# A change to a kernel

A Trainium2 kernel in raw Bass. Each change is traced through the code before it is run; then its result is given, and at the end why.

## The inputs

From the reference program:

~~~python
kernel_name = 'mk_gnn_preln_d4_gnn_r8_bb0fb2'
~~~

The reference program's inputs, by name, type and shape:

~~~text
x: float32 [6250, 128]
src: int32 [100000]
dst: int32 [100000]
edge_attr_128: float32 [100000, 128]
L0_gnn_W: float32 [128, 128]
L0_gnn_att_src: float32 [128]
L0_gnn_att_dst: float32 [128]
L0_gnn_bias: float32 [128]
L1_gnn_Wq: float32 [4, 128, 128]
L1_gnn_Wk: float32 [4, 128, 128]
L1_gnn_gamma: float32 [512]
L1_gnn_beta: float32 [512]
L1_gnn_Wr: float32 [512, 128]
L1_gnn_br: float32 [512]
L1_gnn_Wo: float32 [128, 512]
L1_gnn_bo: float32 [128]
L2_gnn_W_node: float32 [128, 128]
L2_gnn_b_node: float32 [128]
L2_gnn_W_e1: float32 [128, 128]
L2_gnn_b_e1: float32 [128]
L2_gnn_W_e2: float32 [128, 128]
L2_gnn_b_e2: float32 [128]
L2_gnn_W_fc1: float32 [128, 128]
L2_gnn_b_fc1: float32 [128]
L2_gnn_W_fc2: float32 [128, 128]
L2_gnn_b_fc2: float32 [128]
L3_gnn_W1: float32 [128, 256]
L3_gnn_b1: float32 [256]
L3_gnn_W2: float32 [256, 128]
L3_gnn_b2: float32 [128]
~~~

## The kernel

This version passes the check below. Parts that the changes do not touch are left out, as marked.

~~~python
from contextlib import ExitStack
import numpy as np
import concourse.bass as bass
from concourse import mybir
P = 128
C = 8
RING = 4
RING0 = 16
SHARED = 8
RING1 = 10
ROUND, GATHERED = 5, 3
IN_SETUP, IN_TABLES, IN_MAXIMA = 14, 30, 20
# ... lines 13 to 16 left out
HEADS = 4
# ... lines 18 to 39 left out
    def __init__(self, eng, sem, before=0):
        self.eng, self.sem, self.before, self.n = eng, sem, before, 0
# ... lines 42 to 74 left out
    T, NP, N = k.T, k.NP, k.N
    with ExitStack() as ctx:
        sb = lambda n, s, d: ctx.enter_context(nc.sbuf_tensor(n, s, d))
        sem = lambda n: new_semaphore(nc, m, n)
# ... lines 79 to 89 left out
        chain = sem("su_chain")
# ... lines 91 to 93 left out
            def _(sp):
                sp.dma_start(dst_i[:], k.dram["dst_tl"]).then_inc(loaded, 16)
                sp.dma_start(first_i[:], k.dram["dst_first"].partition_broadcast(P)).then_inc(loaded, 16)
                sp.dma_start(last_i[:], k.dram["dst_last"].partition_broadcast(P)).then_inc(loaded, 16)
                sp.dma_start(lo_i[:], k.dram["src_el_t"]).then_inc(loaded, 16)
                sp.dma_start(hi_i[:], k.dram["src_el"]).then_inc(loaded, 16)
                sp.wait_ge(lo_ready, 1)
                sp.dma_start(k.dram["lo_dram"].rearrange("(p t) -> p t", p=P), lo_b[:]).then_inc(stored, 16)
                sp.wait_ge(stored, 16)
                sp.wait_ge(loaded, 80)
            @block.gpsimd
            def _(pool):
                pool.wait_ge(early.idx_loaded, 16)
                gather_straight(pool, k, m, early, k.table[0], 0, IN_SETUP)
# ... lines 108 to 149 left out
    edges = [k.NG * n // 4 for n in range(5)]
# ... lines 151 to 153 left out
def load_x(sp, k, m, x_from, x_loaded):
    for n, (first, last) in enumerate(slabs(k)):
        cols = slice(first * G4, last * G4)
        sp.dma_start(m.x[:, cols, :], x_from.rearrange("(n p) d -> p n d", p=P)[:, cols, :]).then_inc(x_loaded[n], 16)
# ... lines 158 to 168 left out
    NB, NG = k.NB, k.NG
# ... lines 170 to 173 left out
        sb = lambda n, s, d=F32: ctx.enter_context(nc.sbuf_tensor(name + n, s, d))
        sem = lambda n: new_semaphore(nc, m, name + n)
        ps = lambda n: ctx.enter_context(nc.psum_tensor(name + n, [P, 512], F32))
        mv, rstd, shift = sb("mv", [P, NB, 2]), sb("rstd", [P, NB]), sb("shift", [P, NB])
        h = [m.rows[r][:, G4:2 * G4, :] for r in range(4)]
        t_ps = [ps(f"t_ps{b}") for b in range(2)]
        chain, var_ready, std_ready, shift_ready = sem("chain"), sem("var_ready"), sem("std_ready"), sem("shift_ready")
        h_scalar, h_vector, h_raw, t_ready, t_free = sem("h_scalar"), sem("h_vector"), sem("h_raw"), sem("t_ready"), sem("t_free")
        stored = [sem(f"stored{r}") for r in range(4)]
        x_loaded = [sem(f"x_loaded{n}") for n in range(len(slabs(k)))]
# ... lines 184 to 247 left out
                def _(pool):
                    make_constants(pool, m, constants_chain, constants)
# ... lines 250 to 326 left out
    NG, NB = k.NG, k.NB
    with ExitStack() as ctx:
        sb = lambda n, s, d: ctx.enter_context(nc.sbuf_tensor("at_" + n, s, d))
        sem = lambda n: new_semaphore(nc, m, "at_" + n)
        ps = lambda n: ctx.enter_context(nc.psum_tensor("at_" + n, [P, 512], F32))
        wT = sb("wT", [P, P], F32)
        att = sb("att", [P, 2], F32)
        row = sb("row", [1, k.NP], F32)
# ... lines 335 to 339 left out
        copied, moved, chain, turned_ready = sem("copied"), sem("moved"), sem("chain"), sem("turned_ready")
        with nc.Block() as block:
            @block.sync
            def _(sp):
                sp.dma_start(wT[:], k.dram["W0T"]).then_inc(loaded, 16)
                sp.dma_start(att[:, 0:1], k.dram["att_src"].unsqueeze(1)).then_inc(loaded, 16)
                sp.dma_start(att[:, 1:2], k.dram["att_dst"].unsqueeze(1)).then_inc(loaded, 16)
                sp.wait_ge(copied, NG)
                sp.dma_start(k.dram["as_dram"].unsqueeze(0), row[:]).then_inc(moved, 16)
                sp.wait_ge(moved, 16)
                sp.dma_start(a[:], k.dram["as_dram"].rearrange("(b n) -> b n", n=P)).then_inc(moved, 16)
                sp.wait_ge(moved, 32)
            @block.gpsimd
            def _(pool):
                gather_straight(pool, k, m, early, k.table[0], IN_SETUP, IN_TABLES)
# ... lines 355 to 369 left out
            def _(act):
                for g in range(NG):
                    act.wait_ge(spread_ready, g + 1)
                    act.activation(ad[:, g * GN:(g + 1) * GN], d_ps[g % 2][:], ACT.Copy).then_inc(spread, 1)
# ... lines 374 to 391 left out
def lookup_phase(nc, k, m, s_el, early):
    NB, T = k.NB, k.T
# ... lines 394 to 396 left out
        sb = lambda n, s, d: ctx.enter_context(nc.sbuf_tensor("lu_" + n, s, d))
        sem = lambda n: new_semaphore(nc, m, "lu_" + n)
# ... lines 399 to 410 left out
            def _(sp):
                for t, d in ((m.dst_here, "dst_el"), (m.dst_beside[:, 0, :], "dst_before"), (m.dst_beside[:, 1, :], "dst_after")):
                    sp.dma_start(t[:] if d == "dst_el" else t, k.dram[d]).then_inc(early.dst_loaded, 16)
                def load(at):
                    sp.wait_ge(place_free, at.n + 1)
                    sp.dma_start(place[at.r][:], place_rows[:, ds(at.n * (L * P), L * P)]).then_inc(place_ready[at.r], 16)
                skewed(sp, steps, Item, [(0, load)])
            @block.gpsimd
            def _(pool):
                pool.sem_inc(masked_ready, 2)
                for n in range(steps):
                    pool.wait_ge(masked_ready, n + 1)
                    pool.tensor_tensor(away[n % 2][:], m.iota_f[:, 0:NB].unsqueeze(1).to_broadcast([P, L, NB]),
                                       m.src_hi[:, n * L:(n + 1) * L].unsqueeze(2).to_broadcast([P, L, NB]),
                                       ALU.subtract).then_inc(away_ready, 1)
                    gather_straight(pool, k, m, early, k.table[0], IN_SETUP + IN_TABLES + n, 1)
# ... lines 427 to 448 left out
            def _(pe):
                def product(at):
                    pe.wait_ge(onehot_ready, at.n + 1)
                    pe.wait_ge(masked_ready, at.n + 1)
                    for q in range(L):
                        for part in range(3):
                            ins = pe.matmul(block_ps[at.b][:, q, 0:NB], onehot[at.b][:, q * P:(q + 1) * P],
                                            m.as_part[:, part, :], start=(part == 0), stop=(part == 2))
                    ins.then_inc(block_ready, 1)
                skewed(pe, steps, Item, [(0, product)])
def segment_max_phase(nc, k, m, s_el, early):
    T = k.T
    TB, TAIL = T // P, T % P
    with ExitStack() as ctx:
        sb = lambda n, s, d: ctx.enter_context(nc.sbuf_tensor("sg_" + n, s, d))
        sem = lambda n: new_semaphore(nc, m, "sg_" + n)
# ... lines 465 to 474 left out
        t_ps = [[ctx.enter_context(nc.psum_tensor(f"sg_t_ps{n}_{half}", [P, 512], F32)) for half in range(2)] for n in range(3)]
        chain, cols_ready, lines_ready = sem("chain"), sem("cols_ready"), sem("lines_ready")
# ... lines 477 to 496 left out
            def _(pool):
                gather_straight(pool, k, m, early, k.table[0], IN_SETUP + IN_TABLES + T // (2 * C), IN_MAXIMA)
# ... lines 499 to 517 left out
            def _(act):
                for n in range(3):
                    act.wait_ge(turned, 2 * n + 2)
                    act.activation(m.tl[:, n, GN:T], t_ps[n][1][:, 0:T - GN], ACT.Copy).then_inc(taken, 1)
# ... lines 522 to 619 left out
    _, values = nc.values_load_multi_w_load_instructions(
        table[0:1, ds(chunk * C, C)], engines=(eng.engine,), min_val=0, max_val=k.N - 1 if most is None else most,
        skip_runtime_bounds_check_because="setup_phase bounds the bases, and takes this path only where the others fit")
# ... lines 623 to 631 left out
PARTS = 4
# ... lines 633 to 644 left out
    parts = len(landed)
# ... lines 646 to 658 left out
    early = Names()
    early.gathered = [[nc.alloc_semaphore(f"{name}gathered{r}_{q}") for q in range(PARTS)] for r in range(RING1)]
    early.idx_ready = nc.alloc_semaphore(name + "idx_ready")
    early.idx_seen = nc.alloc_semaphore(name + "idx_seen")
    early.all = sum(early.gathered, []) + [early.idx_ready, early.idx_seen]
    return early
def early_rows(nc, name, rows, begun):
    early = Names()
    early.rows, early.begun = rows, begun
    early.gathered = [[nc.alloc_semaphore(f"{name}gathered{r}_{q}") for q in range(2)] for r in range(len(rows))]
    early.idx_loaded, early.dst_loaded = nc.alloc_semaphore(name + "idx_loaded"), nc.alloc_semaphore(name + "dst_loaded")
    early.all = sum(early.gathered, []) + [early.idx_loaded, early.dst_loaded]
# ... lines 671 to 784 left out
def edge_resources(nc, m, ctx, name, onehots=2, early=None, onehot_width=CW):
    sb = lambda n, s, d: ctx.enter_context(nc.sbuf_tensor(name + n, s, d))
    sem = lambda n: new_semaphore(nc, m, name + n)
    s = Names()
    s.early = early
# ... lines 790 to 797 left out
    s.chain = sem("chain")
    return s, sb, sem
def onehot_view(s, wide, b):
    W = CW if wide else W_NARROW
# ... lines 802 to 806 left out
def onehot_of(v, m, s, chunk, w, b):
    W = W_NARROW if w is None else CW
# ... lines 809 to 816 left out
def attention_edges(nc, k, m, acc, ad, early):
    STEPS = C + 7
    with ExitStack() as ctx:
        s, sb, sem = edge_resources(nc, m, ctx, "e0_", early=early, onehot_width=W_NARROW)
# ... lines 821 to 833 left out
        with nc.Block() as block:
            @block.gpsimd
            def _(pool):
                gather_straight(pool, k, m, early, k.table[0], early.begun, len(s.rows) * C)
                both_paths(pool, m, lambda wide: gather_by_window(pool, k, m, s, k.table[0]) if wide
                           else gather_long_ring(pool, k, m, s, k.table[0]))
            @block.scalar
            def _(act):
                def p_of(at):
                    n, chunk, w, b = at.n, at.chunk, at.w, at.b
                    act.wait_ge(diff_ready, n + 1)
                    act.activation(pl[b][:, :, 0], diff[:], ACT.Exp).then_inc(p_ready, 1)
                clear_by_scalar(act, m, acc[:, 1, :]).then_inc(cleared, 1)
                both_paths(act, m, lambda wide: over_chunks(act, k, wide, p_of, RING if wide else len(s.rows)))
            @block.vector
            def _(v):
# ... lines 850 to 854 left out
                def path(wide):
                    W = CW if wide else W_NARROW
# ... lines 857 to 895 left out
            def _(pe):
                def path(wide):
                    W = CW if wide else W_NARROW
# ... lines 899 to 924 left out
    count, rest = rounds_of(k)
# ... lines 926 to 936 left out
def mixed_sum_edges(nc, k, m, name, table):
    NB, NC = k.NB, k.NC
# ... lines 939 to 943 left out
    rounds, rest = rounds_of(k)
# ... lines 945 to 947 left out
        sb = lambda n, s, d: ctx.enter_context(nc.sbuf_tensor(name + n, s, d))
        sem = lambda n: new_semaphore(nc, m, name + n)
        ps = lambda n, s: ctx.enter_context(nc.psum_tensor(name + n, s, F32))
        s = Names()
        acc = m.hT
        s.early, s.onehot_wide = None, None
# ... lines 954 to 984 left out
            def _(sp):
                sp.wait_ge(number_ready, 2)
                sp.dma_start(whole, table.rearrange("(n p) d -> p n d", p=P)).then_inc(whole_loaded, 16)
                sp.wait_ge(whole_loaded, 16)
# ... lines 989 to 1226 left out
def filter_edges(nc, k, m, acc):
    E = C * P
    SETUP = 15
    with ExitStack() as ctx:
        s, sb, sem = edge_resources(nc, m, ctx, "e2_")
# ... lines 1232 to 1255 left out
        with nc.Block() as block:
            @block.sync
            def _(sp):
                for t, d in ((w1, k.dram["We1T"]), (w2, k.dram["We2T"]), (b1, k.dram["b_e1"].unsqueeze(1)),
                             (b2, k.dram["b_e2"].partition_broadcast(3))):
                    sp.dma_start(t[:], d).then_inc(consts, 16)
                def load(at):
                    sp.wait_ge(z1_ready, at.n + 1)
                    sp.dma_start(edge[at.b][:], k.dram["edge_T"][:, ds(at.chunk * E, E)]).then_inc(edge_ready[at.b], 16)
                both_paths(sp, m, lambda wide: over_chunks(sp, k, wide, load))
                sp.wait_ge(consts, 64)
            @block.gpsimd
            def _(pool):
                both_paths(pool, m, lambda wide: gather_program(pool, k, m, s, k.table[2], wide))
            @block.tensor
            def _(pe):
# ... lines 1272 to 1276 left out
                def path(wide):
                    W = CW if wide else W_NARROW
                    def first_product(at):
                        pe.wait_ge(edge_ready[at.b], 16 * (at.pair + 1))
                        pe.wait_ge(z1_free, at.n + 1)
                        for half in range(2):
                            cols = slice(half * 512, (half + 1) * 512)
                            ins = pe.matmul(z1[:, cols], w1[:], edge[at.b][:, cols], start=True, stop=True)
                        ins.then_inc(z1_ready, 1)
                    def second_product(at):
# ... lines 1287 to 1291 left out
                        for t in range(C):
                            cols = slice(t * P, (t + 1) * P)
# ... lines 1294 to 1377 left out
def softmax_edges(nc, k, m, acc, shift_row, top, den, early):
    SHIFTS = 10
    with ExitStack() as ctx:
        s, sb, sem = edge_resources(nc, m, ctx, "e1_", onehots=1, early=early)
        s.rows = m.rows + [m.hT[:, n * C * P:(n + 1) * C * P].rearrange("p (t d) -> p t d", d=P) for n in range(RING1 - RING)]
        s.idx = [sb(f"idx{b}", [P, RING1 * C], I32) for b in range(2)]
        ps = lambda n: ctx.enter_context(nc.psum_tensor("e1_" + n, [P, 512], F32))
# ... lines 1385 to 1397 left out
        t_ps = [ps(f"t{n}") for n in range(2)]
# ... lines 1399 to 1404 left out
        col_ready, col_turned, top_row_ready, top_ready = sem("col_ready"), sem("col_turned"), sem("top_row_ready"), sem("top_ready")
        shifted, p_ready, weights_ready, weights_read = sem("shifted"), sem("p_ready"), sem("weights_ready"), sem("weights_read")
        start, windows, top_row_seen = sem("start"), sem("windows"), sem("top_row_seen")
        def shape(wide):
            W = CW if wide else W_NARROW
# ... lines 1410 to 1419 left out
            def _(sp):
                def load(at):
                    n, chunk, w, b = at.n, at.chunk, at.w, at.b
                    sp.wait_ge(key_free, n + 1)
                    sp.dma_start(key[b][:], k.dram["key_dram"][:, :, ds(chunk_window(sp, k, m, at), CW)]).then_inc(key_ready[b], 16)
                both_paths(sp, m, lambda wide: over_chunks(sp, k, wide, load))
            @block.gpsimd
            def _(pool):
                both_paths(pool, m, lambda wide: gather_windows_of_ring(pool, k, m, s, k.table[1]) if wide
                           else gather_ring(pool, k, m, s, k.table[1], RING))
# ... lines 1430 to 1630 left out
class Node:
    def __init__(self, nc, ctx, k, m, name):
        self.nc, self.ctx, self.k, self.m, self.name = nc, ctx, k, m, name
    def sb(self, n, shape, dt=F32):
        return self.ctx.enter_context(self.nc.sbuf_tensor(self.name + n, shape, dt))
    def ps(self, n):
        return self.ctx.enter_context(self.nc.psum_tensor(self.name + n, [P, 512], F32))
    def sem(self, n):
        return new_semaphore(self.nc, self.m, self.name + n)
# ... lines 1640 to 1643 left out
def attention_output(nc, k, m, acc, ad):
    NB, NG = k.NB, k.NG
    STEPS = 11
    LINES = 4
    with ExitStack() as ctx:
        a = Node(nc, ctx, k, m, "o0_")
        w, bias = a.sb("w", [P, P]), a.sb("bias", [P, P])
        lines, cols = a.sb("lines", [NB, LINES, P]), a.sb("cols", [P, LINES, NB])
        e, top, whole, share = a.sb("e", [P, 2, NB]), a.sb("top", [P, NB]), a.sb("whole", [P, NB]), a.sb("share", [P, 2, NB])
        lines_ps = a.ps("lines_ps")
        y_ps = [[a.ps(f"y{kind}_{b}") for b in range(3)] for kind in range(2)]
        loaded, lines_loaded, lines_ready, chain = a.sem("loaded"), a.sem("lines_loaded"), a.sem("lines_ready"), a.sem("chain")
        shifted, factors, biased = a.sem("shifted"), a.sem("factors"), a.sem("biased")
# ... lines 1657 to 1659 left out
        x_loaded = [a.sem(f"x_loaded{n}") for n in range(len(slabs(k)))]
        with nc.Block() as block:
            @block.sync
            def _(sp):
                for n, row in enumerate((acc[0:1, 1, :], acc[HALF:HALF + 1, 1, :], ad[0:1, :])):
                    sp.dma_start(k.dram["line_dram"][n:n + 1, :], row).then_inc(lines_loaded, 16)
                sp.dma_start(w[:], k.dram["W0"]).then_inc(loaded, 16)
                sp.dma_start(bias[:], k.dram["bias0"].partition_broadcast(P)).then_inc(loaded, 16)
                sp.dma_start(lines[:, 3, :], k.dram["as_dram"].rearrange("(b n) -> b n", n=P)).then_inc(loaded, 16)
                sp.wait_ge(lines_loaded, 48)
                sp.dma_start(lines[:, 0:3, :], k.dram["line_dram"].rearrange("q (b n) -> b q n", n=P)).then_inc(lines_loaded, 16)
                load_x(sp, k, m, k.dram["x_in"], x_loaded)
                sp.wait_ge(loaded, 48)
                sp.wait_ge(lines_loaded, 64)
            @block.gpsimd
            def _(pool):
                pool.wait_ge(loaded, 48)
                add_bias(pool, k, m, bias, x_loaded, biased)
# ... lines 1678 to 1696 left out
            def _(act):
                act.wait_ge(shifted, 1)
                act.activation(e[:], e[:], ACT.Exp).then_inc(factors, 1)
                act.wait_ge(chain, STEPS + 1)
# ... lines 1701 to 1709 left out
            def _(v):
                ch = Chain(v, chain)
                den, most, own_d, own_s = (cols[:, q, :] for q in range(LINES))
# ... lines 1713 to 1722 left out
                v.wait_ge(factors, 1)
# ... lines 1724 to 1727 left out
                v.tensor_tensor(share[:], e[:], whole[:].unsqueeze(1).to_broadcast([P, 2, NB]), ALU.mult).then_inc(chain, 1)
                v.wait_ge(chain, STEPS + 1)
# ... lines 1730 to 1735 left out
                for g in range(NG):
# ... lines 1737 to 1739 left out
                    for b in range(G4):
                        n = g * G4 + b
                        v.scalar_tensor_tensor(m.x[:, n, :], y_ps[0][g % 3][:, b * P:(b + 1) * P], share[:, 0, n:n + 1],
                                               m.x[:, n, :], ALU.mult, ALU.add).then_inc(half_done, 1)
# ... lines 1744 to 1749 left out
def key_phase(nc, k, m, acc, early):
    SCALE = float(P) ** -0.5
    with ExitStack() as ctx:
        a = Node(nc, ctx, k, m, "key_")
        wq, wk, pair = a.sb("wq", [P, HEADS, P]), a.sb("wk", [P, HEADS, P]), a.sb("pair", [P, HEADS, P])
# ... lines 1755 to 1762 left out
        with nc.Block() as block:
            @block.sync
            def _(sp):
                sp.dma_start(wq[:], k.dram["Wq"]).then_inc(loaded, 16)
                sp.dma_start(wk[:], k.dram["Wk"]).then_inc(loaded, 16)
                for g in range(k.NG):
                    sp.wait_ge(taken_low, 2 * (g + 1))
                    sp.wait_ge(taken_high, 2 * (g + 1))
                    sp.dma_start(k.dram["key_dram"][:, :, g * GN:(g + 1) * GN], out[g % OUTS][:]).then_inc(stored[g % OUTS], 16)
                for b in range(OUTS):
                    sp.wait_ge(stored[b], 16 * ((k.NG - b + OUTS - 1) // OUTS))
            @block.gpsimd
            def _(pool):
                first_turn(pool, k, m, early, k.table[1])
            @block.tensor
            def _(pe):
# ... lines 1779 to 1783 left out
                for g in range(k.NG):
                    for h in range(HEADS):
# ... lines 1786 to 1788 left out
                        pe.matmul(key_ps[(g * HEADS + h) % BANKS][:], pair[:, h, :], m.hT[:, g * GN:(g + 1) * GN], start=True, stop=True
                                  ).then_inc(key_ready, 1)
            @block.vector
            def _(v):
                v.wait_ge(pair_ready, 1)
                v.tensor_scalar(pair[:].rearrange("p h d -> p (h d)"), pair_ps[:], SCALE, None, ALU.mult).then_inc(pair_kept, 1)
                for g in range(k.NG):
# ... lines 1796 to 1800 left out
                    v.memset(acc[:, 0:2, g * GN:(g + 1) * GN], 0.0).then_inc(cleared, 1)
                v.wait_ge(cleared, 3 * k.NG)
            @block.scalar
            def _(act):
                for g in range(k.NG):
                    if g >= OUTS:
                        act.wait_ge(stored[g % OUTS], 16 * (g // OUTS))
                    for h in range(2, HEADS):
                        act.wait_ge(key_ready, HEADS * g + h + 1)
# ... lines 1810 to 1861 stand in the diff
        bo, gamma, beta, br = a.sb("bo", [P, P]), a.sb("gamma", [P, HEADS]), a.sb("beta", [P, HEADS]), a.sb("br", [P, HEADS])
        wro = a.sb("wro", [P, P])
# ... lines 1864 to 1873 stand in the diff
        join_chain, stats_chain, scaled, hn_ready, turned, gated = (
            a.sem(n) for n in ("join_chain", "stats_chain", "scaled", "hn_ready", "turned", "gated"))
# ... lines 1876 to 1897 stand in the diff
            def _(pool):
                pool.wait_ge(setup, 3)
# ... lines 1900 to 1905 stand in the diff
                    act.activation(rstd[g % 2][:], mv[:, :, 1], ACT.Sqrt, bias=m.eps[:]).then_inc(std_ready, 1)
                def normalize(g):
                    deviation(g)
                    act.wait_ge(scaled, g + 1)
                    for b in range(G4):
                        act.activation(heads[g % 2][:, b, :], heads[g % 2][:, b, :], ACT.Identity,
                                       bias=shift[g % 2][:, b:b + 1], scale=rstd[g % 2][:, b:b + 1]).then_inc(hn_ready, 1)
                def gate(g):
                    if g >= 1:
                        act.wait_ge(y_ready, g)
                    for h in range(HEADS):
                        act.wait_ge(turned, HEADS * g + h + 1)
                        act.activation(joined[h], t_ps[h % 2][:], ACT.Silu, bias=beta[:, h:h + 1],
                                       scale=gamma[:, h:h + 1]).then_inc(gated, 1)
                normalize(0)
                for g in range(NG):
                    act.preload_act_table_set("silu_and_others")
                    gate(g)
                    if g + 1 < NG:
# ... lines 1925 to 1936 stand in the diff
                            pe.wait_ge(heads_free, G4 * (g - 1) + b + 1)
                        at = slice((g * G4 + b) * P, (g * G4 + b + 1) * P)
                        for h in range(HEADS):
                            ins = pe.matmul(heads_ps[b][:, h * P:(h + 1) * P], acc[:, h, at], wq[:, h, :], start=True, stop=True)
                        ins.then_inc(heads_ready, 1)
                def turn_heads(g):
                    pe.wait_ge(hn_ready, G4 * (g + 1))
                    for h in range(HEADS):
                        if HEADS * g + h >= 2:
                            pe.wait_ge(gated, HEADS * g + h - 1)
                        for b in range(G4):
                            ins = pe.transpose(t_ps[h % 2][:, b * P:(b + 1) * P], heads[g % 2][:, b, h * P:(h + 1) * P], m.ident[:])
# ... lines 1949 to 1954 stand in the diff
                        at = slice((g * G4 + b) * P, (g * G4 + b + 1) * P)
                        pe.matmul(y_ps[g % 2][:, b * P:(b + 1) * P], m.hT[:, at], wro[:], start=True, stop=False)
                        pe.wait_ge(gated, HEADS * (g + 1))
                        for h in range(HEADS):
# ... lines 1959 to 1966 stand in the diff
                        products(g + 2)
# ... lines 1968 to 1978 stand in the diff
                    for h in range(HEADS):
                        cols = slice(h * P, (h + 1) * P)
                        v.scalar_tensor_tensor(heads[g % 2][:, b, cols], heads_ps[b][:, cols], factor[:, n, h:h + 1],
                                               h_rows[g % 2][:, b, :], ALU.mult, ALU.add).then_inc(join_chain, 1)
                def measure(g, b):
                    n = g * G4 + b
# ... lines 1985 to 1989 left out
                def scale(g, between):
# ... lines 1991 to 1997 left out
                    ch.step(v.reciprocal(rstd[g % 2][:], rstd[g % 2][:]))
# ... lines 1999 to 2006 left out
                def to_x(g):
# ... lines 2008 to 2010 left out
                    v.tensor_tensor(x, x, y_ps[g % 2][:].rearrange("p (b d) -> p b d", b=G4), ALU.add).then_inc(y_taken, 1)
                def group(g, between=None):
                    v.wait_ge(h_rows_loaded[g % 2], 16 * (g // 2 + 1))
                    if g >= 2:
                        v.wait_ge(turned, HEADS * (g - 1))
                    join(g, 0)
                    join(g, 1)
                    measure(g, 0)
                    measure(g, 1)
                    join(g, 2)
                    join(g, 3)
                    measure(g, 2)
# ... lines 2023 to 2028 stand in the diff
                        group(g + 1, before)
                    elif before is not None:
                        before()
                measure_x(NG - 2)
                to_x(NG - 1)
                measure_x(NG - 1)
                v.wait_ge(measured, G4 * NG)
def filter_output(nc, k, m, acc):
    NG = k.NG
    with ExitStack() as ctx:
        a = Node(nc, ctx, k, m, "o2_")
        w1, w2, b1, bias = a.sb("w1", [P, P]), a.sb("w2", [P, P]), a.sb("b1", [P, 1]), a.sb("bias", [P, P])
        low, top = [a.sb(f"low{b}", [P, GN]) for b in range(2)], [a.sb(f"top{b}", [P, GN]) for b in range(2)]
        mid = [a.sb(f"mid{b}", [P, GN]) for b in range(2)]
        z_ps, y_ps = [a.ps(f"z{b}") for b in range(2)], [a.ps(f"y{b}") for b in range(2)]
        loaded, biased, z_ready, abs_ready, exp_ready, low_ready = (
            a.sem(n) for n in ("loaded", "biased", "z_ready", "abs_ready", "exp_ready", "low_ready"))
        top_ready, mid_ready, y_ready, y_taken, measured = (a.sem(n) for n in ("top_ready", "mid_ready", "y_ready", "y_taken", "measured"))
        x_loaded = [a.sem(f"x_loaded{n}") for n in range(len(slabs(k)))]
        with nc.Block() as block:
            @block.sync
            def _(sp):
                for t, d in ((w1, k.dram["Wf1T"]), (w2, k.dram["Wf2T"]), (b1, k.dram["b_fc1"].unsqueeze(1)), (bias, k.dram["b_fc2"].partition_broadcast(P))):
                    sp.dma_start(t[:], d).then_inc(loaded, 16)
                load_x(sp, k, m, k.dram["x_dram"], x_loaded)
                sp.wait_ge(loaded, 64)
            @block.gpsimd
            def _(pool):
                pool.wait_ge(loaded, 64)
                add_bias(pool, k, m, bias, x_loaded, biased)
            @block.tensor
            def _(pe):
                pe.wait_ge(loaded, 64)
                def first(g):
                    if g >= 2:
                        pe.wait_ge(abs_ready, g - 1)
                        pe.wait_ge(top_ready, g - 1)
                    pe.matmul(z_ps[g % 2][:], w1[:], acc[:, g * GN:(g + 1) * GN], start=True, stop=True).then_inc(z_ready, 1)
# ... lines 2067 to 2080 left out
            def _(act):
                act.preload_act_table_set("natural_log_exp_and_others")
                act.wait_ge(loaded, 64)
                for g in range(NG):
# ... lines 2085 to 2088 left out
                    act.activation(t[:], z_ps[g % 2][:], ACT.Abs, bias=b1[:]).then_inc(abs_ready, 1)
                    act.activation(top[g % 2][:], z_ps[g % 2][:], ACT.Relu, bias=b1[:]).then_inc(top_ready, 1)
                    act.wait_ge(abs_ready, g + 1)
                    act.activation(t[:], t[:], ACT.Exp, scale=-1.0).then_inc(exp_ready, 1)
                    act.wait_ge(exp_ready, g + 1)
                    act.activation(t[:], t[:], ACT.Ln, bias=1.0).then_inc(low_ready, 1)
            @block.vector
            def _(v):
                v.wait_ge(loaded, 64)
                def middle(g):
                    v.wait_ge(low_ready, g + 1)
                    v.wait_ge(top_ready, g + 1)
                    if g >= 2:
                        v.wait_ge(y_ready, g - 1)
                    v.scalar_tensor_tensor(mid[g % 2][:], low[g % 2][:], -LOG2, top[g % 2][:], ALU.add, ALU.add).then_inc(mid_ready, 1)
# ... lines 2104 to 2106 left out
                def to_x(g):
# ... lines 2108 to 2110 left out
                    v.tensor_tensor(x, x, y_ps[g % 2][:].rearrange("p (b d) -> p b d", b=G4), ALU.add).then_inc(y_taken, 1)
# ... lines 2112 to 2121 left out
def perceptron_output(nc, k, m, x_to):
    with ExitStack() as ctx:
        a = Node(nc, ctx, k, m, "o3_")
        w1, w2, b1, bias = a.sb("w1", [P, 2 * P]), a.sb("w2", [P, 2, P]), a.sb("b1", [P, 2]), a.sb("bias", [P, P])
        mid = [a.sb(f"mid{b}", [P, 2, GN]) for b in range(2)]
        z_ps, y_ps = [[a.ps(f"z{b}_{half}") for half in range(2)] for b in range(2)], [a.ps(f"y{b}") for b in range(2)]
        loaded, z_ready, mid_ready, chain, y_ready, y_free = (
            a.sem(n) for n in ("loaded", "z_ready", "mid_ready", "chain", "y_ready", "y_free"))
        kept = a.sem("kept")
        with nc.Block() as block:
            @block.sync
            def _(sp):
                for t, d in ((w1, k.dram["W1"]), (w2, k.dram["W2"]), (b1, k.dram["b1"]), (bias, k.dram["b2"].partition_broadcast(P))):
                    sp.dma_start(t[:], d).then_inc(loaded, 16)
                sp.wait_ge(loaded, 64)
                def keep(at):
                    sp.wait_ge(y_free, at.n + 3)
                    sp.dma_start(x_to.rearrange("(n p) d -> p n d", p=P)[:, ds(at.n * G4, G4), :],
                                 m.x[:, ds(at.n * G4, G4), :]).then_inc(kept, 16)
                skewed(sp, k.NG, Item, [(0, keep)])
                sp.wait_ge(kept, 16 * k.NG)
            @block.tensor
            def _(pe):
# ... lines 2145 to 2151 left out
                def second(at):
                    pe.wait_ge(y_free, at.n + 1)
                    pe.wait_ge(mid_ready, 2 * at.n + 6)
                    for q in range(G4):
                        cols = slice(q * P, (q + 1) * P)
# ... lines 2157 to 2162 left out
            def _(act):
                act.wait_ge(loaded, 64)
                act.sem_inc(y_ready, 2)
                def relu(at):
                    act.wait_ge(y_ready, at.n + 1)
                    for half in range(2):
                        act.wait_ge(z_ready, 2 * at.n + half + 1)
                        act.activation(mid[at.b][:, half, :], z_ps[at.b][half][:], ACT.Relu, bias=b1[:, half:half + 1]
                                       ).then_inc(mid_ready, 1)
                skewed(act, k.NG, Item, [(0, relu)])
            @block.vector
            def _(v):
                v.wait_ge(loaded, 64)
                v.sem_inc(y_free, 2)
                def to_x(at):
                    ch = Chain(v, chain, at.n * 2)
                    v.wait_ge(y_ready, at.n + 3)
                    add_to_x(v, m, at.n, y_ps[at.b], bias, ch)
                    ch.close(2)
                    v.sem_inc(y_free, 1)
                skewed(v, k.NG, Item, [(-1, to_x)])
def build(nc, k):
    k.NC, k.NB, k.NG, k.NW = k.T // C, k.NP // P, k.NP // GN, k.NP // CW
    m = Names()
    m.semaphores = []
    def sbuf(ctx, name, shape, dt=F32):
        return ctx.enter_context(nc.sbuf_tensor("m_" + name, shape, dt))
    def nodes(ctx, layer):
        m.x = sbuf(ctx, f"x_{layer}", [P, k.NB, P])
    with ExitStack() as whole:
# ... lines 2193 to 2200 left out
        m.ident = sbuf(whole, "ident", [P, P])
        m.ones = sbuf(whole, "ones", [P, P])
# ... lines 2203 to 2206 left out
        m.hT = sbuf(whole, "hT", [P, k.NP])
        m.stats = m.rows[2][:, 0:G4, :].rearrange("p t d -> p (t d)")[:, 0:6 * k.NB].rearrange("p (n c) -> p n c", c=6)
        with ExitStack() as layer:
# ... lines 2210 to 2216 left out
            with ExitStack() as first:
# ... lines 2218 to 2221 left out
                m.src_hi, m.as_part = sbuf(first, "src_hi", [P, k.T]), sbuf(first, "as_part", [P, 3, k.NB], BF16)
                with ExitStack() as su:
                    m.base_f = sbuf(su, "base_f", [P, k.T])
                    setup_phase(nc, k, m, early)
                attention_tables_phase(nc, k, m, ad, early)
                s_el = sbuf(first, "s_el", [P, k.T])
                m.dst_here, m.dst_beside = sbuf(first, "dst_here", [P, k.T], I32), sbuf(first, "dst_beside", [P, 2, k.T], I32)
# ... lines 2229 to 2232 left out
            acc = sbuf(layer, "acc0", [P, 2, k.NP])
            attention_edges(nc, k, m, acc, ad, early)
            m.x = m.more[:, 0:k.NB * P].rearrange("p (n d) -> p n d", d=P)
            attention_output(nc, k, m, acc, ad)
            norm_phase(nc, k, m, "n1_", k.table[1], x_to=k.dram["x_dram"], hT_to=k.dram["hT_dram"])
        early = early_semaphores(nc, "g1_")
        with ExitStack() as layer:
            acc = sbuf(layer, "acc1", [P, HEADS, k.NP])
            key_phase(nc, k, m, acc, early)
# ... lines 2242 to 2256 stand in the diff
        nodes(whole, 3)
        with ExitStack() as layer:
            acc = sbuf(layer, "acc2", [P, k.NP])
            filter_edges(nc, k, m, acc)
            filter_output(nc, k, m, acc)
            norm_phase(nc, k, m, "n3_", k.table[3])
# ... lines 2263 to 2266 left out
def kernel(**inputs):
# ... lines 2268 to 2270 left out
    N, E = a["x"].shape[0], a["src"].shape[0]
    NP, T = padded(N, E)
    EP = T * P
    x = np.zeros((NP, P), np.float32)
# ... lines 2275 to 2305 left out
    k.N, k.NP, k.T = N, NP, T
    k.dram = {name: nc.dram_tensor(name, value.shape, mybir.dt.from_np(value.dtype), kind="ExternalInput").ap()
              for name, value in arrays.items()}
# ... lines 2309 to 2312 left out
        k.dram[name] = nc.dram_tensor(name, shape, dt).ap()
# ... lines 2314 to 2317 left out
~~~

## The check

Each version is built for the chip and then run in the instruction-level simulator with its race detector on. The run must end, and the outputs must be finite and agree with the reference within bounds. A version can fail by a data race, a semaphore race, a deadlock, NaN or inf, wrong values, a read of memory that it has not written, or a refusal by the build. The simulator fills memory that was never written with NaN and refuses most reads of bytes that still belong to an earlier tile. The race detector takes semaphore waits and drains, with what follows from them, as order. Queue order serves between TensorE's matmuls and transposes, except in the row-tile case below; on another engine it does not order a compute instruction's write after an earlier compute instruction's read, whatever the distance. It also counts as data races, when nothing orders them, two engines on one PSUM bank and 32-partition quadrant, reads included; two matmuls from different row tiles of one tiling mode into one bank and quadrant; and two Pool instructions in which different Q7 cores both read or both write the same 16 partitions, the cores being counted from each operand's start partition. A wait on an engine's compute instruction covers its earlier compute instructions. Most reads of SBUF or PSUM bytes last written under another tensor's name are refused, padding included.

## Change 1, to the kernel above

~~~diff
--- before.py
+++ after.py
@@ -1810,52 +1810,12 @@
                         act.activation(out[g % OUTS][:, h, :], key_ps[(g * HEADS + h) % BANKS][:], ACT.Copy).then_inc(taken_high, 1)
                     for h in range(2, HEADS):
                         clear_by_scalar(act, m, acc[:, h, g * GN:(g + 1) * GN]).then_inc(cleared, 1)
-def factor_phase(nc, k, m, shift_row, top, den, factor):
-    PARTS = 4
-    with ExitStack() as ctx:
-        a = Node(nc, ctx, k, m, "fa_")
-        negative, inverse = a.sb("negative", [HEADS, 1]), a.sb("inverse", [P, HEADS])
-        f_ps, den_ps = a.ps("f_ps"), a.ps("den_ps")
-        den_ready, top_ready, row_ready, cols_ready, factor_ready, chain = (
-            a.sem(n) for n in ("den_ready", "top_ready", "row_ready", "cols_ready", "factor_ready", "chain"))
-        edges = [k.NB * n // PARTS for n in range(PARTS + 1)]
-        hT_loaded = a.sem("hT_loaded")
-        with nc.Block() as block:
-            @block.sync
-            def _(sp):
-                for n in range(PARTS):
-                    cols = slice(edges[n] * P, edges[n + 1] * P)
-                    sp.dma_start(m.hT[:, cols], k.dram["hT_dram"][:, cols]).then_inc(hT_loaded, 16)
-                sp.wait_ge(hT_loaded, 16 * PARTS)
-            @block.tensor
-            def _(pe):
-                pe.matmul(den_ps[:, 0:HEADS], m.ones[:], den[:], start=True, stop=True).then_inc(den_ready, 1)
-                for n in range(PARTS):
-                    pe.wait_ge(row_ready, n + 1)
-                    for b in range(edges[n], edges[n + 1]):
-                        ins = pe.matmul(f_ps[:, b * HEADS:(b + 1) * HEADS], shift_row[:, b * P:(b + 1) * P],
-                                        m.ident[0:HEADS, 0:HEADS], start=True, stop=True)
-                ins.then_inc(cols_ready, 1)
-            @block.scalar
-            def _(act):
-                act.wait_ge(top_ready, 1)
-                for n in range(PARTS):
-                    row = shift_row[:, edges[n] * P:edges[n + 1] * P]
-                    act.activation(row, row, ACT.Exp, bias=negative[:]).then_inc(row_ready, 1)
-            @block.vector
-            def _(v):
-                v.tensor_scalar(negative[:], top[:], -1.0, None, ALU.mult).then_inc(top_ready, 1)
-                v.wait_ge(den_ready, 1)
-                v.reciprocal(inverse[:], den_ps[:, 0:HEADS]).then_inc(chain, 1)
-                v.wait_ge(chain, 1)
-                v.wait_ge(cols_ready, 1)
-                v.tensor_tensor(factor[:], f_ps[:, 0:k.NB * HEADS].rearrange("p (b h) -> p b h", h=HEADS),
-                                inverse[:].unsqueeze(1).to_broadcast([P, k.NB, HEADS]), ALU.mult).then_inc(factor_ready, 1)
-                v.wait_ge(factor_ready, 1)
-def softmax_output(nc, k, m, acc, factor):
+def softmax_output(nc, k, m, acc, shift_row, top, den, factor):
     F = HEADS * P
     NG = k.NG
     STATS = 9
+    PARTS = 4
+    edges = [k.NB * n // PARTS for n in range(PARTS + 1)]
     with ExitStack() as ctx:
         a = Node(nc, ctx, k, m, "o1_")
         wr, br_rep, wq, wo = (m.rows[2 + n // 2][:, n % 2 * HEADS:(n % 2 + 1) * HEADS, :] for n in range(4))
@@ -1864,10 +1824,15 @@
         heads = [a.sb(f"heads{b}", [P, G4, F]) for b in range(2)]
         joined = [m.rows[h // 2][:].rearrange("p t d -> p (t d)")[:, h % 2 * GN:(h % 2 + 1) * GN] for h in range(HEADS)]
         h_rows = [a.sb("h_rows", [P, G4, P])[:], br_rep]
+        negative, inverse = a.sb("negative", [HEADS, 1]), a.sb("inverse", [P, HEADS])
         stats, mv = a.sb("stats", [P, G4, 6]), a.sb("mv", [P, G4, 2])
         rstd, shift = [a.sb(f"rstd{b}", [P, G4]) for b in range(2)], [a.sb(f"shift{b}", [P, G4]) for b in range(2)]
         heads_ps = [a.ps(f"heads_ps{b}") for b in range(G4)]
         t_ps, y_ps = [a.ps(f"t_ps{b}") for b in range(2)], [a.ps(f"y_ps{b}") for b in range(2)]
+        f_ps, den_ps = y_ps[1][:, 0:k.NB * HEADS], y_ps[1][:, 2 * P:2 * P + HEADS]
+        den_ready, top_ready, row_ready, cols_ready, factor_ready, inverse_ready = (
+            a.sem(n) for n in ("den_ready", "top_ready", "row_ready", "cols_ready", "factor_ready", "inverse_ready"))
+        wq_loaded, hT_loaded = a.sem("wq_loaded"), a.sem("hT_loaded")
         loaded, setup, setup_ps = a.sem("loaded"), a.sem("setup"), a.sem("setup_ps")
         heads_ready, heads_free, h_rows_free = (a.sem(n) for n in ("heads_ready", "heads_free", "h_rows_free"))
         h_rows_loaded = [a.sem(f"h_rows_loaded{b}") for b in range(2)]
@@ -1876,22 +1841,30 @@
         y_ready, y_taken, biased = a.sem("y_ready"), a.sem("y_taken"), a.sem("biased")
         var_ready, std_ready, measured = a.sem("var_ready"), a.sem("std_ready"), a.sem("measured")
         x_loaded = [a.sem(f"x_loaded{n}") for n in range(len(slabs(k)))]
-        parts = ((wq, k.dram["WqT"]), (wr, k.dram["Wr"]), (wo, k.dram["WoT"]), (br[:], k.dram["br"]),
+        parts = ((wr, k.dram["Wr"]), (wo, k.dram["WoT"]), (br[:], k.dram["br"]),
                  (bo[:], k.dram["bo"].partition_broadcast(P)), (gamma[:], k.dram["gamma"]), (beta[:], k.dram["beta"]))
         with nc.Block() as block:
             @block.sync
             def _(sp):
+                sp.dma_start(wq, k.dram["WqT"]).then_inc(wq_loaded, 16)
                 for t, d in parts:
                     sp.dma_start(t, d).then_inc(loaded, 16)
-                load_x(sp, k, m, k.dram["x_dram"], x_loaded)
                 for g in range(NG):
                     if g == 1:
+                        for n in range(PARTS):
+                            cols = slice(edges[n] * P, edges[n + 1] * P)
+                            sp.dma_start(m.hT[:, cols], k.dram["hT_dram"][:, cols]).then_inc(hT_loaded, 16)
                         sp.wait_ge(setup_ps, 1)
+                    if g == 2:
+                        sp.wait_ge(cols_ready, PARTS)
+                        load_x(sp, k, m, k.dram["x_dram"], x_loaded)
                     if g >= 2:
                         sp.wait_ge(h_rows_free, g - 1)
                     sp.dma_start(h_rows[g % 2], k.table[1].rearrange("(n p) d -> p n d", p=P)[:, g * G4:(g + 1) * G4, :]
                                  ).then_inc(h_rows_loaded[g % 2], 16)
                 sp.wait_ge(loaded, 16 * len(parts))
+                sp.wait_ge(wq_loaded, 16)
+                sp.wait_ge(hT_loaded, 16 * PARTS)
                 for b in range(2):
                     sp.wait_ge(h_rows_loaded[b], 16 * ((NG + 1 - b) // 2))
             @block.gpsimd
@@ -1900,6 +1873,10 @@
                 add_bias(pool, k, m, bo, x_loaded, biased)
             @block.scalar
             def _(act):
+                act.wait_ge(top_ready, 1)
+                for n in range(PARTS):
+                    row = shift_row[:, edges[n] * P:edges[n + 1] * P]
+                    act.activation(row, row, ACT.Exp, bias=negative[:]).then_inc(row_ready, 1)
                 act.wait_ge(loaded, 16 * len(parts))
                 def deviation(g):
                     act.wait_ge(var_ready, g + 1)
@@ -1925,12 +1902,19 @@
                         normalize(g + 1)
             @block.tensor
             def _(pe):
-                pe.wait_ge(setup, 1)
-                for h in range(HEADS):
-                    pe.matmul(y_ps[0][:, 0:P], wr[:, h, :], wo[:, h, :], start=(h == 0), stop=(h == HEADS - 1))
-                for h in range(HEADS):
-                    ins = pe.matmul(y_ps[0][:, P:2 * P], br_rep[:, h, :], wo[:, h, :], start=(h == 0), stop=(h == HEADS - 1))
-                ins.then_inc(setup_ps, 1)
+                def set_up():
+                    pe.wait_ge(setup, 1)
+                    for h in range(HEADS):
+                        pe.matmul(y_ps[0][:, 0:P], wr[:, h, :], wo[:, h, :], start=(h == 0), stop=(h == HEADS - 1))
+                    for h in range(HEADS):
+                        ins = pe.matmul(y_ps[0][:, P:2 * P], br_rep[:, h, :], wo[:, h, :], start=(h == 0), stop=(h == HEADS - 1))
+                    ins.then_inc(setup_ps, 1)
+                def columns(n):
+                    pe.wait_ge(row_ready, n + 1)
+                    for b in range(edges[n], edges[n + 1]):
+                        ins = pe.matmul(f_ps[:, b * HEADS:(b + 1) * HEADS], shift_row[:, b * P:(b + 1) * P],
+                                        m.ident[0:HEADS, 0:HEADS], start=True, stop=True)
+                    ins.then_inc(cols_ready, 1)
                 def products(g):
                     for b in range(G4):
                         if g >= 1:
@@ -1949,6 +1933,10 @@
                         ins.then_inc(turned, 1)
                 def output(g):
                     pe.wait_ge(setup, 3)
+                    if g == 0:
+                        pe.wait_ge(hT_loaded, 16 * PARTS)
+                    if g == 1:
+                        pe.wait_ge(factor_ready, PARTS)
                     if g >= 2:
                         pe.wait_ge(y_taken, g - 1)
                     for b in range(G4):
@@ -1959,8 +1947,15 @@
                             ins = pe.matmul(y_ps[g % 2][:, b * P:(b + 1) * P], joined[h][:, b * P:(b + 1) * P], wo[:, h, :],
                                             start=False, stop=(h == HEADS - 1))
                     ins.then_inc(y_ready, 1)
+                pe.matmul(den_ps, m.ones[:], den[:], start=True, stop=True).then_inc(den_ready, 1)
+                columns(0)
+                pe.wait_ge(wq_loaded, 16)
                 products(0)
+                set_up()
+                columns(1)
                 products(1)
+                columns(2)
+                columns(3)
                 for g in range(NG):
                     turn_heads(g)
                     if g + 2 < NG:
@@ -1968,11 +1963,19 @@
                     output(g)
             @block.vector
             def _(v):
+                v.tensor_scalar(negative[:], top[:], -1.0, None, ALU.mult).then_inc(top_ready, 1)
+                v.wait_ge(den_ready, 1)
+                v.reciprocal(inverse[:], den_ps).then_inc(inverse_ready, 1)
+                v.wait_ge(inverse_ready, 1)
                 v.wait_ge(loaded, 16 * len(parts))
                 v.tensor_copy(br_rep, over(br[:], [P, HEADS, P])).then_inc(setup, 1)
-                v.wait_ge(setup_ps, 1)
-                v.tensor_copy(wro[:], y_ps[0][:, 0:P]).then_inc(setup, 1)
-                v.tensor_tensor(bo[:], bo[:], y_ps[0][:, P:2 * P], ALU.add).then_inc(setup, 1)
+                def factors(n):
+                    v.wait_ge(cols_ready, n + 1)
+                    blocks = slice(edges[n], edges[n + 1])
+                    v.tensor_tensor(factor[:, blocks, :], f_ps.rearrange("p (b h) -> p b h", h=HEADS)[:, blocks, :],
+                                    inverse[:].unsqueeze(1).to_broadcast([P, edges[n + 1] - edges[n], HEADS]), ALU.mult).then_inc(factor_ready, 1)
+                    v.wait_ge(factor_ready, n + 1)
+                factors(0)
                 def join(g, b):
                     n = g * G4 + b
                     v.wait_ge(heads_ready, n + 1)
@@ -2023,6 +2026,11 @@
                     measure(g, 3)
                     scale(g, between)
                 group(0)
+                v.wait_ge(setup_ps, 1)
+                v.tensor_copy(wro[:], y_ps[0][:, 0:P]).then_inc(setup, 1)
+                v.tensor_tensor(bo[:], bo[:], y_ps[0][:, P:2 * P], ALU.add).then_inc(setup, 1)
+                for n in range(1, PARTS):
+                    factors(n)
                 for g in range(NG):
                     before = (lambda: to_x(g - 1)) if g >= 1 else None
                     if g + 1 < NG:
@@ -2242,15 +2250,13 @@
             clear_semaphores(nc, m)
             m.semaphores += early.all
             factor = sbuf(layer, "factor", [P, k.NB, HEADS])
-            with ExitStack() as ctx:
-                top = sbuf(ctx, "top", [HEADS, 1])
-                den = sbuf(ctx, "den", [P, HEADS])
-                shift_row = sbuf(ctx, "shift_row", [HEADS, k.NP])
-                softmax_edges(nc, k, m, acc, shift_row, top, den, early)
-                factor_phase(nc, k, m, shift_row, top, den, factor)
+            top = sbuf(layer, "top", [HEADS, 1])
+            den = sbuf(layer, "den", [P, HEADS])
             with ExitStack() as ctx:
                 nodes(ctx, 2)
-                softmax_output(nc, k, m, acc, factor)
+                shift_row = m.x[0:HEADS].rearrange("p n d -> p (n d)")
+                softmax_edges(nc, k, m, acc, shift_row, top, den, early)
+                softmax_output(nc, k, m, acc, shift_row, top, den, factor)
                 norm_phase(nc, k, m, "n2_", x_to=k.dram["x_dram"],
                            product=(k.dram["WnT"], k.dram["b_node"], k.table[2]))
         clear_semaphores(nc, m)
~~~

### Trace

1. The diff, in order.
 - `factor_phase` goes, with its own block, its banks `f_ps` and `den_ps`, and its barrier.
 - `softmax_output` gains `shift_row, top, den`, `PARTS = 4` and `edges`.
 - New `negative`, `inverse`; `f_ps, den_ps = y_ps[1][:, 0:k.NB * HEADS], y_ps[1][:, 2 * P:2 * P + HEADS]`; new semaphores.
 - SP: `wq` gets its own semaphore; `hT` loads move to g == 1; `load_x` moves to g == 2 behind `cols_ready`.
 - ACT: four exps come ahead of `loaded`.
 - PE: `set_up` and `columns(n)` become functions; `output` gains waits on `hT_loaded` and `factor_ready`; the prologue is reordered.
 - DVE: negation, reciprocal, `factors(n)`; the `wro` and `bo` work moves behind `group(0)`.
 - `build`: `top`, `den` move to the layer scope; `shift_row` becomes a view of `m.x`.

2. `shift_row = m.x[0:HEADS].rearrange("p n d -> p (n d)")`. Is it the same shape and name for its users? m.x is [128, NB, 128], so four partitions of NB*128 = NP floats, as before. The writer (`softmax_edges`) and the readers (ACT exp, PE columns) all use the tensor x_2, so no name changes under the reads. Space: the old [HEADS, NP] tensor cost NP*4 bytes per partition and x_2 costs the same, so the peak in `softmax_edges` hardly moves. `top`, `den`, `negative` and `inverse` add only small columns. It closes.

3. Does `load_x` overwrite rows 0 to 3 of m.x too early? SP runs `sp.wait_ge(cols_ready, PARTS)` first. Each `columns(n)` ends in `ins.then_inc(cols_ready, 1)`, so 4 means that all four parts are read. Each part waited for `row_ready` n + 1, which orders ACT's in-place exps too. Closed by that wait.

4. Is `hT` loaded before use? It is read first in `output(0)`, after `pe.wait_ge(hT_loaded, 16 * PARTS)` = 64, the total of four DMAs of 16. `softmax_edges` used `hT` as ring rows, but its block has ended. `wq` has 16 awaited before `products(0)`. `parts` lost one entry, and `16 * len(parts)` follows it. Closed.

5. Widths in y_ps[1]. Does f_ps reach den_ps at column 256? It would need NB > 64. The SBUF tensors acc1, hT and x_2 together take 24*NP bytes per partition; NB = 64 gives 192 KiB, and `rows` (16 KiB) and `heads` (16 KiB) on top pass the 208 KiB usable. So NB is below 64 and the columns are disjoint. The bytes do not overlap, but both views lie in one 2 KiB bank.

6. Deadlock. PE: den matmul, columns(0), products(0), which has no `heads_free` wait since g is 0, set_up on setup ≥ 1, columns(1), products(1) on heads_free 1..4. DVE: top_ready, den_ready, setup to 1, factors(0) on cols_ready 1, group(0) on h_rows_loaded[0], which SP issues with no wait. ACT: exps on top_ready, then normalize(0). After group(0) DVE waits for setup_ps 1, which PE reached before products(1). Then factors(1..3) need cols_ready 2, 3, 4; columns(2) follows products(1), whose heads_free comes from group(0). SP at g == 1 waits for setup_ps, at g == 2 for cols_ready 4. No cycle appears on the printed lines.

7. Now the shared bank, first trip. DVE: `v.tensor_scalar(negative[:], ...).then_inc(top_ready, 1)`, `v.wait_ge(den_ready, 1)`, `v.reciprocal(inverse[:], den_ps).then_inc(inverse_ready, 1)`. The reciprocal reads y_ps[1], all four quadrants. PE: after the den matmul comes `columns(0)`, whose only wait is `pe.wait_ge(row_ready, n + 1)` = 1, and it writes y_ps[1] on 128 partitions. What orders that write after the reciprocal? row_ready 1 comes from ACT's first exp, which waited for top_ready 1, and top_ready comes from the instruction before the reciprocal. `inverse_ready` is waited for only by DVE itself. So no chain leads from the reciprocal to columns(0). In the removed phase `den_ps` and `f_ps` were two `a.ps` banks, so this pair met nothing there.

8. Could the disjoint columns save it? The Trainium skill's PSUM page says collisions go by bank and 32-partition quadrant, whatever bytes are touched, with a TensorE write against a VectorE read raising the error. The check counts such a pair as a data race too. The suspicion stands.

9. Next trips. factors(0) reads `f_ps`, waiting for cols_ready 1 and incrementing factor_ready to 1. PE goes on to columns(1) after set_up, which waited for setup 1. That increment is on the `br_rep` copy, issued before factors(0), so it does not cover factors(0). columns(1) waits for row_ready 2 from ACT, which never waits for factor_ready. Unordered: PE writes y_ps[1] while DVE may read it.

10. Middle and last trips. columns(2) stands behind products(1), whose heads_free waits reach group(0) and therefore cover factors(0). factors(1) comes after group(0), reading once cols_ready is 2; nothing holds columns(2) or columns(3) behind it. factors(2) reads at cols_ready 3, with columns(3) unordered beside it. factors(3) waits for cols_ready 4, so it is clean. `output(1)` waits for factor_ready 4 before writing y_ps[1]; that protects only the later reuse of the bank.

11. The other bank, y_ps[0]: set_up writes it, DVE reads it after setup_ps 1, and `output(0)` waits for setup 3. Ordered. `factor` is read for blocks 0 to 3 in group(0); factors(0) filled NB//4 blocks, at least 12, since the ring rows in hT need NB ≥ 48. The remaining parts are ready before group(1). Values look right.

12. Weighing: lifetimes, counts and progress hold. The fault met first is the unordered pair in y_ps[1], columns(0) writing against the reciprocal of den_ps, followed by columns(1) against factors(0) and columns(2), (3) against factors(1), (2). No printed wait orders any of them. The forecast is a data race by PSUM bank conflict.

Verdict before the run: it fails with a data race (chance of passing: 5 in 100).

### Result

The version failed with a data race.

~~~text
PsumBankConflict: PSUM bank conflict (core 0): PE WRITE(o1_y_ps1) and the earlier DVE READ(o1_y_ps1) both use PSUM bank 7, partitions 0-31, and nothing orders them: the earlier instruction is DVE instruction #4253 and engine PE is only synchronized with DVE instructions through #4252.
Prior Instruction I-18688 : DVE Reciprocal wait:S[o1_den_ready]>=1 out=[dt.float32@o1_inverse_set:[[4, 128], [1, 4]]] in=[dt.float32@o1_y_ps1_set+256:[[512, 128], [1, 4]]]  update:S[o1_inverse_ready]++1
Current Instruction I-17754 :  PE Matmult wait:S[o1_row_ready]>=1 out=[dt.float32@o1_y_ps1_set:[[512, 128], [1, 4]]] in=[dt.float32@m_ident_set:[[128, 4], [1, 4]], dt.float32@m_x_2_set:[[6656, 4], [1, 128]]] start_tensor_calc=True stop_tensor_calc=True tile_size=(32, 128) tile_position=(0, 0) 
~~~

## Trying a fix

Step 7's pair: the message's DVE #4253 is the Reciprocal at o1_y_ps1+256, while PE, synchronized through #4252, runs columns(0) on o1_row_ready. Steps 9 and 10 name its siblings. columns(n) must wait for the preceding DVE read; no printed spare bank exists, so waits fit.

~~~diff
--- before.py
+++ after.py
@@ -1911,4 +1911,8 @@
                     ins.then_inc(setup_ps, 1)
                 def columns(n):
+                    if n == 0:
+                        pe.wait_ge(inverse_ready, 1)
+                    else:
+                        pe.wait_ge(factor_ready, n)
                     pe.wait_ge(row_ready, n + 1)
                     for b in range(edges[n], edges[n + 1]):
~~~

Each write to y_ps[1] now follows the previous DVE read: inverse_ready 1 covers the reciprocal, and factor_ready 1, 2, 3 cover factors(0), (1), (2). The new risk is a cycle. factors(n) needs only cols_ready n + 1, and group(0) with setup_ps needs nothing from columns(2), so progress holds. Counts and space stay as they were. What remains is a second fault in the reordered prologue or left-out lines, hidden by the first stop. Chance of passing: 88 in 100.

The patched version passed the check.

The pass confirms that the waits order every `columns(n)` after the reads before it, and that no deadlock follows; it was not run on a chip. The patch cures the fault. It gives up the overlap of the `columns(n)` with the reciprocal and `factors(0)` to `factors(2)`. "no printed spare bank exists" is wrong: `t_ps` is idle until `turn_heads(0)`, so its two banks were another place, given waits before that reuse. Moving `f_ps` there whole would part `columns(0)` from the reciprocal, but each later `columns(n)` would still need to be ordered with `factors(n - 1)`, since both would still use one bank.

## Why change 1 failed

The deciding rule, bank and quadrant whatever the bytes, stands in the Trainium skill's PSUM page and in the check. Before the change, `den_ps` and `f_ps` were two `a.ps` banks, and the single read of `f_ps` waited until all the columns were written.

By that page a real overlap of a TensorE write and a VectorE read raises `PSUM_COLLISION` and mostly spoils the read, so a chip is exposed too. Whether this pair would overlap in time was not run.

The trace in hindsight. The forecast was right, and step 7 decided it. Step 5's bound fits the printed size: a row of 6656 floats makes NB 52, so 208 columns end below 256. Step 10 rested on left-out lines for `heads_free`, whose increments are not printed. The further pairs that steps 9 and 10 raised were not run on their own, since the first conflict stopped the check. The patched version orders all of them, so its pass does not show which of them the check would have reported. That pass also settles the deadlock doubt for its own order of waits.

To carry over. When a change packs results that had their own PSUM banks into one, check each access to that bank and quadrant, read or write, against every access by another engine, disjoint columns included, and follow the semaphore to the exact instruction that increments it: a wait met by the instruction before the read does not cover the read.
